# A change to a kernel

A Trainium2 kernel in Tile. Each change is traced through the code before it is run; then its result is given, and at the end why.

## The inputs

From the reference program:

~~~python
kernel_name = 'mk_gps_d1_gnn_r8_0d0820'
~~~

The reference program's inputs, by name, type and shape:

~~~text
x: float32 [1250, 512]
src: int32 [40000]
dst: int32 [40000]
L0_gnn_W1: float32 [512, 1024]
L0_gnn_b1: float32 [1024]
L0_gnn_W2: float32 [1024, 512]
L0_gnn_b2: float32 [512]
L0_gnn_eps: float32 [1]
L0_mix_W_qkv: float32 [1536, 512]
L0_mix_W_out: float32 [512, 512]
L0_mix_b_out: float32 [512]
L0_ffn_router_w: float32 [16, 512]
L0_ffn_router_b: float32 [16]
L0_ffn_w1: float32 [16, 256, 512]
L0_ffn_b1: float32 [16, 256]
L0_ffn_w2: float32 [16, 512, 256]
L0_ffn_b2: float32 [16, 512]
~~~

## The kernel

This version passes the check below. Parts that the changes do not touch are left out, as marked.

~~~python
from contextlib import ExitStack
import concourse.bass as bass
import concourse.tile as tile
from concourse import mybir
from concourse._compat import with_exitstack
F32 = mybir.dt.float32
F32R = mybir.dt.float32r
F16 = mybir.dt.float16
I32 = mybir.dt.int32
U32 = mybir.dt.uint32
AF = mybir.ActivationFunctionType
ALU = mybir.AluOpType
AX = mybir.AxisListType
PSUM = bass.MemoryType.PSUM
DRAM = bass.MemoryType.DRAM
N = 1250
D = 512
HID = 1024
H, DH = 8, 64
E, FF = 16, 256
NE = 40000
LN_EPS = 1e-5
P = 128
NT = (N + P - 1) // P
ROWS = [min(P, N - t * P) for t in range(NT)]
DC = D // P
HC = HID // P
FC = FF // P
HP = H // 2
GROUPS = [(0, 4), (4, 3), (7, 3)]
CHUNKS = [(t * P, sum(ROWS[t:t + n])) for t, n in GROUPS]
WMAX = max(w for _, w in CHUNKS)
PROJ = [(0, 2), (2, 2), (4, 3), (7, 3)]
GIN = [(7, 3), (0, 3), (3, 4)]
ROUTES = [(7, 3), (0, 3), (3, 2), (5, 2)]
GW = 4 * P
XR = 5
BT = 2
EARLY = 4
SQ = (8, 3)
SQUARES = 64
SCALE_AT = 20
WO = 12
VIA = (12, 13)
NCK = (NE + P - 1) // P
TAIL = NE - (NCK - 1) * P
BANK = 51
def window(c):
    part = (c + 0.5) / NCK
    half = 3 + 19 * (part * (1 - part)) ** 0.5
    lo = max(round(c * P * N / NE - half), 0)
    end = min(int((c * P + P - 1) * N / NE + half) + 1, N)
    split_at = GIN[0][0] * P
    for k in list(range(0, split_at, BANK)) + list(range(split_at, N, BANK)):
        if lo + 1 == k:
            lo = k
        elif k == end - 1:
            end = k
    return lo, end - lo
LO, WIDE = zip(*[window(c) for c in range(NCK)])
WIN = max(WIDE)
AG = 4
SLOTS = 27
MAXSLOTS = E + (2 * N - E) // P
PLACES = E * NT
DUMMY = N
XS = 2048.0
@with_exitstack
def gps_layer(ctx: ExitStack, tc: tile.TileContext, x, edges, spans, eye, g_w1, g_b1, g_w2, g_b2, g_eps,
              w_qkv, w_out, b_out, router_w, router_b, e_w1, e_b1, e_w2, e_b2, out):
    nc = tc.nc
    def f32(ap):
        return ap.bitcast(F32)
    def everywhere(ap, n):
        return bass.AP(tensor=ap.tensor, offset=ap.offset, ap=[[0, n], [1, ap.shape[-1]]])
    const = ctx.enter_context(tc.tile_pool(name="const", bufs=1))
    small = ctx.enter_context(tc.tile_pool(name="small", bufs=4))
    dram = ctx.enter_context(tc.tile_pool(name="dram", bufs=1, space=DRAM))
    d_base = dram.tile([2, P, DC, N], F32, name="d_base")
    d_xr = dram.tile([NT * P, D], F32, name="d_xr")
    d_q = dram.tile([2, D, N], F32, name="d_q")
    d_k = dram.tile([2, D, N], F32, name="d_k")
    d_w = dram.tile([2, E, P, 2, DC * FF], F16, name="d_w")
    d_y = dram.tile([N + P, D + E], F32, name="d_y")
    ident = const.tile([P, P], F32, name="ident")
    ln_eps = const.tile([P, 1], F32, name="ln_eps")
    nc.vector.memset(ln_eps, LN_EPS)
    b1 = const.tile([P, HC], F32, name="b1")
    eps1 = const.tile([P, 1], F32, name="eps1")
    flag = const.tile([1, 1], I32, name="flag")
    k_exp = const.tile([P, 1], I32, name="k_exp")
    v_exp = const.tile([P, 1], I32, name="v_exp")
    o_exp = const.tile([P, 1], I32, name="o_exp")
    esquares = const.tile([P, 4, E], F32, name="esquares")
    e_exp = esquares[:, :3].bitcast(I32)
    def layernorm(dst, src, r):
        stats = small.tile([P, nc.vector.BN_STATS_DIM], F32, name="stats")
        nc.vector.bn_stats(stats[:r], src[:r])
        mv = small.tile([P, nc.vector.BN_AGGR_DIM], F32, name="mv")
        nc.vector.bn_aggr(mv[:r], stats[:r])
        rstd = small.tile([P, 1], F32, name="rstd")
        nc.scalar.activation(rstd[:r], mv[:r, 1:2], AF.Sqrt, bias=ln_eps[:r])
        nc.vector.reciprocal(rstd[:r], rstd[:r])
        nc.vector.tensor_scalar(dst[:r], src[:r], mv[:r, 0:1], rstd[:r], op0=ALU.subtract, op1=ALU.mult)
    def transposed(pt, src, r, pe=nc.tensor):
        for c in range(DC):
            pe.transpose(pt[:, c, :r], src[:r, c * P:(c + 1) * P], ident[:r, :r])
    def split(hi, lo, src, sub):
        nc.scalar.copy(hi, src)
        sub.tensor_tensor(lo, src, f32(hi), ALU.subtract)
    def three(ps, terms, pe=nc.tensor, begin=True, end=True):
        n = len(terms)
        for i, ((ah, al), (bh, bl)) in enumerate(terms):
            pe.matmul(ps, ah, bh, start=(begin and i == 0), stop=False)
            pe.matmul(ps, al, bh, start=False, stop=False)
            pe.matmul(ps, ah, bl, start=False, stop=(end and i == n - 1))
    ps1 = ExitStack()
    mmp = ps1.enter_context(tc.tile_pool(name="mmp", bufs=4, space=PSUM))
    avp = ps1.enter_context(tc.tile_pool(name="avp", bufs=2, space=PSUM))
    cntp = ps1.enter_context(tc.tile_pool(name="cntp", bufs=2, space=PSUM))
    def counting():
        split_at = GIN[0][0] * P
        for start, stop in ((split_at, N), (0, split_at)):
            own = [c for c in range(NCK) if LO[c] < stop and LO[c] + WIDE[c] > start]
            parts = []
            for c in own:
                d, end = max(LO[c], start), min(LO[c] + WIDE[c], stop)
                parts.append([])
                while d < end:
                    k = start + (d - start) // BANK * BANK
                    n = min(end, k + BANK) - d
                    parts[-1].append((k, d, n))
                    d += n
            final = {k: c for c, ps in zip(own, parts) for k, d, n in ps}
            banks = {}
            for i, c in enumerate(own):
                if i % AG == 0:
                    n = min(AG, len(own) - i)
                    a4 = ep.tile([P, P, AG], F16, name="a4", bufs=3)
                    nc.vector.tensor_tensor(a4[:, :, :n], io_lo[:, :, :n],
                                            low[:, None, c:c + n].to_broadcast([P, P, n]), ALU.is_equal)
                b = ep.tile([P, NT, WIN], F16, name="b", bufs=7)
                turn = next(onehots)
                turn.tensor_scalar(b[:, :, :WIDE[c]], io_win[:, :, :WIDE[c]], win[:, c:c + 1], None,
                                        op0=ALU.is_equal)
                for k, d, n in parts[i]:
                    new = k not in banks
                    if new:
                        banks[k] = cntp.tile([P, NT, BANK], F32, name="cnt")
                    nc.tensor.matmul(banks[k][:, :, d - k:d - k + n], a4[:, :, i % AG],
                                     b[:, :, d - LO[c]:d - LO[c] + n], start=new, stop=(c == final[k]),
                                     skip_group_check=True)
                    if c == final[k]:
                        w = min(BANK, stop - k)
                        nc.scalar.copy(cts[start][:, :, k - start:k - start + w], banks.pop(k)[:, :, :w])
                yield
    def share(of, on):
        k = 0
        while True:
            k += of
            yield nc.gpsimd if k >= on else nc.vector
            k %= on
    counter = counting()
    onehots = share(0, 1)
    def count(n):
        for _ in range(n):
            next(counter, None)
    keep = ExitStack()
    ctp = keep.enter_context(tc.tile_pool(name="ctp", bufs=1))
    cts = {0: ctp.tile([P, NT, GIN[0][0] * P], F16, name="ct0")}
    x16 = ctp.tile([P, 2, NT, D], F16, name="x16")
    first = ExitStack()
    xop = ExitStack()
    ep = xop.enter_context(tc.tile_pool(name="edges", bufs=1, side="right"))
    cts[GIN[0][0] * P] = ep.tile([P, NT, N - GIN[0][0] * P], F16, name="ct1")
    low = ep.tile([P, NCK], F16, name="low")
    win = ep.tile([P, NCK], F32, name="win")
    io_lo = ep.tile([P, P, AG], F16, name="io_lo")
    io_win = ep.tile([P, NT, WIN], F16, name="io_win")
    wk = first.enter_context(tc.tile_pool(name="wk", bufs=6))
    xo = xop.enter_context(tc.tile_pool(name="xo", bufs=1, side="right"))
    hpool = xop.enter_context(tc.tile_pool(name="heads", bufs=2, side="right"))
    xT = xo.tile([P, 2, DC, N], F32R, name="xT", tag="xo")
    wq = hpool.tile([P, 2, DC, D], F32R, name="wq", tag="head")
    wk_ = hpool.tile([P, 2, DC, D], F32R, name="wk_", tag="head")
    lna = ExitStack()
    lw = lna.enter_context(tc.tile_pool(name="lnw", bufs=2))
    xts = {}
    xns = {}
    stats = {}
    flat = {}
    wts = []
    ALLBUT = {mybir.EngineType.PE, mybir.EngineType.Activation, mybir.EngineType.DVE, mybir.EngineType.Pool,
              mybir.EngineType.SP}
    def load_x(t):
        r = ROWS[t]
        xts[t] = lw.tile([P, D], F32, name="xt", bufs=NT)
        nc.sync.dma_start(xts[t][:r], x[t * P:t * P + r, :])
    def load_w(c0, c):
        st = lw.tile([P, D], F32, name="wst", bufs=4) if c0 < 2 * D else lw.tile([P, D], F32, name="xt", bufs=NT)
        nc.sync.dma_start(st, w_qkv[c * P:(c + 1) * P, c0:c0 + D])
        wts.append(st)
    def weights(w, c, sub, first=False):
        nc.scalar.copy(w[:, 0, c, :], wts[0])
        lo = sub.tensor_tensor(w[:, 1, c, :], wts[0], f32(w[:, 0, c, :]), ALU.subtract)
        if first:
            tc.keep_in_program_order(lo)
        wts.pop(0)
    def square(w, which):
        for c in range(DC):
            junk = lw.tile([P, D], F16, name="junk", bufs=1)
            nc.scalar.activation(junk, f32(w[:, 0, c, :]), AF.Square, accum_out=squares[:, which, c:c + 1])
    def pin(t, ins):
        if t < 2:
            tc.keep_in_program_order(ins)
    def norm_a(t):
        r = ROWS[t]
        sums = small.tile([P, nc.vector.BN_STATS_DIM], F32, name="stats")
        pin(t, nc.vector.bn_stats(sums[:r], xts[t][:r]))
        mv = small.tile([P, nc.vector.BN_AGGR_DIM], F32, name="mv")
        pin(t, nc.vector.bn_aggr(mv[:r], sums[:r]))
        rstd = small.tile([P, 1], F32, name="rstd")
        nc.scalar.activation(rstd[:r], mv[:r, 1:2], AF.Sqrt, bias=ln_eps[:r])
        stats[t] = (mv, rstd)
    def norm_b(t):
        r = ROWS[t]
        mv, rstd = stats.pop(t)
        xns[t] = lw.tile([P, D], F32, name="xn", bufs=7)
        pin(t, nc.vector.reciprocal(rstd[:r], rstd[:r]))
        pin(t, nc.vector.tensor_scalar(xns[t][:r], xts[t][:r], mv[:r, 0:1], rstd[:r], op0=ALU.subtract, op1=ALU.mult))
    def norm_c(t):
        r = ROWS[t]
        flat[t] = mmp.tile([P, DC, P], F32, name="mm")
        transposed(flat[t], xns[t], r)
        nc.scalar.copy(xT[:, 0, :, t * P:t * P + r], flat[t][:, :, :r])
    def norm_d(t):
        r = ROWS[t]
        cols = slice(t * P, t * P + r)
        pt = flat[t]
        pin(t, nc.vector.tensor_tensor(xT[:, 1, :, cols], pt[:, :, :r], f32(xT[:, 0, :, cols]), ALU.subtract))
    def norm_f(t):
        r = ROWS[t]
        cols = slice(t * P, t * P + r)
        pt = flat.pop(t)
        bt = lw.tile([P, DC, P], F32, name="bt")
        nc.scalar.activation(bt[:, :, :r], pt[:, :, :r], AF.Copy, scale=eps1)
        nc.sync.dma_start(d_base[0, :, :, cols], bt[:, :, :r])
    def norm_e(t):
        r = ROWS[t]
        xr = lw.tile([P, D], F32, name="xr")
        nc.gpsimd.tensor_add(xr[:r], xts[t][:r], xns[t][:r])
        nc.gpsimd.tensor_add(xr[:r], xr[:r], bias[:r])
        nc.sync.dma_start(d_xr[t * P:t * P + r, :], xr[:r])
        tc.keep_in_program_order(nc.scalar.activation(x16[:r, 0, t, :], xns[t][:r], AF.Copy, scale=XS))
        nc.vector.scalar_tensor_tensor(x16[:r, 1, t, :], xns.pop(t)[:r], XS, x16[:r, 0, t, :], op0=ALU.mult,
                                       op1=ALU.subtract)
    def load_chunk(n, pool, queue=nc.sync, **kw):
        w, e, i = n // (2 * E), n // 2 % E, n % 2
        st = pool.tile([P, D], F32, name="wst", **kw)
        queue.dma_start(st, (e_w1, e_w2)[w][e].rearrange("p a b -> p (a b)")[:, i * D:(i + 1) * D])
        return e, w, i, st
    def expert_squares(ns, pool, ahead, **kw):
        loaded = [load_chunk(n, pool, **kw) for n in ns[:ahead]]
        for n in list(ns[ahead:]) + [None] * len(loaded):
            if n is not None:
                loaded.append(load_chunk(n, pool, **kw))
            e, w, i, st = loaded.pop(0)
            nc.scalar.activation(st, st, AF.Square, accum_out=esquares[:, 2 * w + i, e:e + 1])
            yield
    with tc.tile_pool(name="prep", bufs=1) as pp:
        ei = pp.tile([P, 2, NCK], I32, name="ei")
        lw_ = pp.tile([P, 2, NCK], F16, name="lw_")
        off = pp.tile([P, NCK], F32, name="off")
        t1 = pp.tile([P, NCK], I32, name="t1")
        t2 = pp.tile([P, NCK], F32, name="t2")
        bias = lw.tile([P, D], F32, name="bias", bufs=1)
        squares = pp.tile([P, 3, DC], F32, name="squares")
        ones32 = pp.tile([P, P], F32, name="ones32")
        bias2 = lw.tile([P, D], F32, name="bias2", tag="xr")
        order = ExitStack()
        if True:
# ... lines 282 to 296 left out
            far = pp.tile([P, 1], F32, name="far")
# ... lines 298 to 303 left out
            pf = avp.tile([1, P], F32, name="pf", tag="pav")
# ... lines 305 to 318 left out
        def edge_values():
            nc.vector.tensor_scalar(t1, ei[:, 0, :], P - 1, None, op0=ALU.bitwise_and)
            nc.vector.tensor_copy(low, t1)
            nc.vector.memset(low[TAIL:, NCK - 1:], -1.0)
            nc.vector.tensor_scalar(t1, ei[:, 0, :], 7, None, op0=ALU.arith_shift_right)
            nc.vector.tensor_copy(t2, t1)
            nc.vector.scalar_tensor_tensor(win, t2, float(WIN), win, op0=ALU.mult, op1=ALU.add)
            nc.vector.scalar_tensor_tensor(win, off, -1e4, win, op0=ALU.mult, op1=ALU.add)
        def exponents(i, n):
            ps = avp.tile([P, n * DC], F32, name="pf", tag="pav")
            nc.tensor.matmul(ps, ones32, squares[:, i:i + n, :].rearrange("p a b -> p (a b)"), start=True, stop=True)
            total = small.tile([P, n], F32, name="total")
            nc.vector.tensor_reduce(total, ps.rearrange("p (a b) -> p a b", a=n), AX.X, ALU.add)
            e = small.tile([P, n], I32, name="exps")
            nc.vector.tensor_scalar(e, total.bitcast(I32), 23, None, op0=ALU.arith_shift_right)
            return e
        def power(dst, e, top, most):
            nc.vector.tensor_scalar(e, e, 1, None, op0=ALU.add)
            nc.vector.tensor_scalar(e, e, 1, None, op0=ALU.arith_shift_right)
            nc.vector.tensor_scalar(e, e, -1, top, op0=ALU.mult, op1=ALU.add)
            nc.vector.tensor_scalar(e, e, most, None, op0=ALU.min)
            nc.vector.tensor_scalar(dst, e, 23, None, op0=ALU.arith_shift_left)
        def key_scale():
            e = exponents(0, 2)
            both = small.tile([P, 1], I32, name="both")
            nc.vector.tensor_tensor(both, e[:, 0:1], e[:, 1:2], ALU.add)
            power(k_exp, both, 273, 250)
            nc.vector.tensor_scalar(o_exp, both, -1, 381, op0=ALU.mult, op1=ALU.add)
        def value_scale():
            e = exponents(2, 1)
            power(v_exp, e, 200, 200)
            nc.vector.tensor_tensor(o_exp, o_exp, e, ALU.subtract)
            nc.vector.tensor_scalar(o_exp, o_exp, 1, 254, op0=ALU.max, op1=ALU.min)
            nc.vector.tensor_scalar(o_exp, o_exp, 23, None, op0=ALU.arith_shift_left)
        def project(w, pr, ci):
            a, n = PROJ[ci][0] * P, sum(ROWS[PROJ[ci][0]:sum(PROJ[ci])])
            ps = mmp.tile([P, WMAX], F32, name="mm")
            m = slice(pr * P, (pr + 1) * P)
            three(ps[:, :n], [((w[:, 0, c, m], w[:, 1, c, m]), (xT[:, 0, c, a:a + n], xT[:, 1, c, a:a + n]))
                              for c in range(DC)])
            return ps
        def projected(ps, dst, scale, pr, ci):
            a, n = PROJ[ci][0] * P, sum(ROWS[PROJ[ci][0]:sum(PROJ[ci])])
            hi = wk.tile([P, WMAX], F32R, name="qhi", tag="wk")
            lo = wk.tile([P, WMAX], F32R, name="qlo", tag="wk")
            nc.scalar.activation(hi[:, :n], ps[:, :n], AF.Copy, scale=scale)
            nc.vector.scalar_tensor_tensor(lo[:, :n], ps[:, :n], scale, f32(hi[:, :n]), op0=ALU.mult, op1=ALU.subtract)
            for i, t in ((0, hi), (1, lo)):
                nc.sync.dma_start(dst[i, pr * P:(pr + 1) * P, a:a + n], f32(t[:, :n]))
# ... lines 368 to 373 left out
        if True:
# ... lines 375 to 387 left out
            for ci in range(len(PROJ)):
                for w, dst, scale in ((wq, d_q, DH ** -0.5), (wk_, d_k, f32(k_exp))):
                    for pr in range(HP):
                        if u == 28:
                            wv = hpool.tile([P, 2, DC, D], F32R, name="wv", tag="head")
# ... lines 393 to 421 left out
                        if u == 6:
                            squaring = expert_squares(range(SQUARES), lw, 3, bufs=4, queue=nc.sync)
                        if u >= 6:
                            squared += 2.4
# ... lines 426 to 436 left out
    vp = att.enter_context(tc.tile_pool(name="vp", bufs=1, reuse_waits="tile"))
    v = vp.tile([P, NT, H, 2 * DH], F32R, name="v")
    v16 = vp.tile([P, NT, H, DH], F16, name="v16")
    rp = att.enter_context(tc.tile_pool(name="rp", bufs=6, reuse_waits="tile"))
    for t in range(NT):
        r = ROWS[t]
        cols = slice(t * P, t * P + r)
        ps = mmp.tile([P, D], F32, name="mm")
# ... lines 445 to 452 left out
    oT = xo.tile([P, 2, HP, N], F32R, name="oT", tag="xo")
    def load_head(h):
        t = hpool.tile([P, 3, N], F32R, name="qk", tag="head")
        rows = slice(h * DH, (h + 1) * DH)
        for i in range(2):
            nc.sync.dma_start(f32(t[i * DH:(i + 1) * DH, 0, :]), d_q[i, rows, :])
            for s in range(2):
                nc.sync.dma_start(f32(t[s * DH:(s + 1) * DH, 1 + i, :]), d_k[i, rows, :])
        return t
    def expert_scales():
        ones32 = wk.tile([P, P], F32, name="ones32", tag="wk")
        nc.gpsimd.memset(ones32, 1.0)
        work = wk.tile([P, 8 + FC, E], F32, name="work", tag="wk")
# ... lines 466 to 470 left out
        ps = mmp.tile([P, 5, E], F32, name="psq", tag="mm")
# ... lines 472 to 487 left out
    onehots = share(0, 1)
    squaring = expert_squares(range(SQUARES, 4 * E), wk, 2, tag="wk")
    units = [(h, ci, m) for h in range(H) for ci in range(len(CHUNKS)) for m in range(NT)]
    heads = {0: load_head(0), 1: load_head(1)}
# ... lines 492 to 494 left out
    def scores(u):
# ... lines 496 to 501 left out
        ps = mmp.tile([P, WMAX], F32, name="mm")
        for i in range(2):
            nc.tensor.matmul(ps[:r, :w], qk[:, 1 + i, m * P:m * P + r], qk[:, 0, a:a + w], start=(i == 0), stop=(i == 1))
        hi = rp.tile([P, WMAX], F32R, name="rhi")
        lo = rp.tile([P, WMAX], F16, name="rlo")
# ... lines 507 to 509 left out
    def attend(u):
# ... lines 511 to 513 left out
        if m == 0:
            pav[u[:2]] = avp.tile([P, WMAX], F32, name="pav")
# ... lines 516 to 523 left out
        if m == NT - 1:
            del pav[u[:2]]
            pr, s = h // 2, h % 2
            if (pr, ci) not in op:
                op[pr, ci] = wk.tile([P, WMAX], F32, name="op", tag="wk")
            o = op[pr, ci]
            tmp = wk.tile([DH, WMAX], F32, name="tmp", tag="wk")
# ... lines 531 to 535 left out
    LOOK = 3
    for i in range(len(units) + LOOK):
# ... lines 538 to 542 left out
        if i % SQ[1] == 0 and i >= SQ[0]:
            next(squaring, None)
        if i == SCALE_AT:
            expert_scales()
    onehots = share(0, 1)
    wo = hpool.tile([P, 2, HP, D], F32R, name="wo", tag="head")
    for c in range(HP):
        st = wk.tile([P, D], F32, name="wst", tag="wk")
# ... lines 551 to 556 left out
    gp = g1.enter_context(tc.tile_pool(name="gp", bufs=1, reuse_waits="tile"))
    g0 = ExitStack()
    gw = g0.enter_context(tc.tile_pool(name="gw", bufs=4, reuse_waits="tile"))
    sw = g0.enter_context(tc.tile_pool(name="sw0", bufs=4, reuse_waits="tile"))
    w1 = gp.tile([P, 2, DC, HID], F32R, name="w1")
    def split_experts(ns, pool, ahead, ve=nc.vector, se=nc.scalar, st_=nc.sync, lag=False):
        loaded = [load_chunk(n, pool, bufs=5) for n in ns[:ahead]]
        for n in list(ns[ahead:]) + [None] * ahead:
# ... lines 565 to 567 left out
            parts = pool.tile([P, 2, D], F16, name="parts", bufs=4)
# ... lines 569 to 590 left out
    def split_some(n):
        for _ in range(n):
            next(splitting, None)
    def gin_weights(gw, w, src):
        st = gw.tile([P, D], F32, name="wst", bufs=5)
        nc.sync.dma_start(st, src)
        split(w[:, 0], w[:, 1], st, nc.vector)
    def span(ci):
        t, n = GIN[ci]
        return t * P, sum(ROWS[t:t + n])
    rT = {}
    hT = {}
    def counts_of(ci):
        a, w = span(ci)
        start = a if ci == 0 else 0
        return cts[start][:, :, a - start:a - start + w]
    def neigh(ci, c, pool, pe=nc.tensor):
        a, w = span(ci)
        ps = pool()
        for s in range(NT):
            for i in range(2):
                pe.matmul(ps[:, :w], x16[:, i, s, c * P:(c + 1) * P], counts_of(ci)[:, s, :],
                          start=(s == 0 and i == 0), stop=(s == NT - 1 and i == 1))
        return ps
    def load_own(ci, c):
        a, w = span(ci)
        bt = gw.tile([P, GW], F32, name="bt", bufs=BT)
        nc.sync.dma_start(bt[:, :w], d_base[bass.ds(stray, 1), :, c, a:a + w].rearrange("a p n -> (a p) n"))
        return bt
    stray = nc.values_load(flag[0:1, 0:1], engines=(mybir.EngineType.SP,), min_val=0, max_val=1,
                           skip_runtime_bounds_check_because="a comparison's outcome")
    rT[0] = gp.tile([P, 2, DC, GW], F32R, name="rT")
    for c in range(DC):
        bt = load_own(0, c)
        w = span(0)[1]
        ps = neigh(0, c, lambda: mmp.tile([P, GW], F32, name="mm"))
        r = gw.tile([P, GW], F32, name="r", tag="gw")
# ... lines 628 to 631 left out
    for t in range(NT):
        r = ROWS[t]
        cols = slice(t * P, t * P + r)
        xr = gw.tile([P, D], F32, name="xr", tag="gw")
        nc.sync.dma_start(xr[:r], d_xr[t * P:t * P + r, :])
        ps = mmp.tile([P, D], F32, name="mm")
# ... lines 638 to 650 left out
    rt = ctx.enter_context(tc.tile_pool(name="rt", bufs=1, side="right", reuse_waits="tile"))
    gw = g2.enter_context(tc.tile_pool(name="gw2", bufs=4, side="right", reuse_waits="tile"))
    g3 = ExitStack()
    g4 = ExitStack()
    sw = g3.enter_context(tc.tile_pool(name="sw", bufs=4, side="right", reuse_waits="tile"))
    hp2 = g3.enter_context(tc.tile_pool(name="hp2", bufs=1, side="right", reuse_waits="tile"))
    nps = g4.enter_context(tc.tile_pool(name="nps", bufs=2, space=PSUM, reuse_waits="tile"))
    tps = g4.enter_context(tc.tile_pool(name="tps", bufs=1, space=PSUM, reuse_waits="tile"))
    lps = g4.enter_context(tc.tile_pool(name="lps", bufs=2, space=PSUM, reuse_waits="tile"))
    tab = g4.enter_context(tc.tile_pool(name="tab", bufs=1, space=PSUM, reuse_waits="tile"))
    hps = g4.enter_context(tc.tile_pool(name="hps", bufs=2, space=PSUM, reuse_waits="tile"))
    w2 = hp2.tile([P, 2, HC, D], F32R, name="w2")
    def iota(shape, pattern, name, base=0, mult=0):
        t = rt.tile(shape, F32, name=name)
        nc.gpsimd.iota(t, pattern=pattern, base=base, channel_multiplier=mult, allow_small_or_imprecise_dtypes=True)
        return t
    rw = rt.tile([P, DC, E], F32, name="rw")
    nc.gpsimd.dma_start(rw, router_w.rearrange("(c p) e -> p c e", p=P))
    valid = rt.tile([P, 1], F32, name="valid")
    colid16 = rt.tile([P, PLACES], F16, name="colid16")
    before = rt.tile([P, P], F16, name="before")
    until = rt.tile([E, E], F16, name="until")
    ones = rt.tile([P, P], F16, name="ones")
    upto = rt.tile([P, E], F16, name="upto0")
    u_exp = rt.tile([P, 2, E], I32, name="u_exp")
    e = rt.tile([P, 3, E], I32, name="e")
    rsum = rt.tile([P, E], F32, name="rsum")
    norms = rt.tile([P, NT, 2], F32, name="norms")
    nc.gpsimd.memset(norms, 0.0)
    rb = rt.tile([P, E], F32, name="rb")
    nc.gpsimd.dma_start(rb, everywhere(router_b, P))
    eb1 = rt.tile([P, E, FC], F32, name="eb1")
    nc.gpsimd.dma_start(eb1, e_b1)
    zero = gw.tile([P, D], F32, name="zero", tag="gw")
# ... lines 685 to 693 left out
    spare = rt.tile([1, P], F16, name="spare")
    nc.gpsimd.iota(spare, pattern=[[1, P]], base=DUMMY, channel_multiplier=0, allow_small_or_imprecise_dtypes=True)
    eb2 = rt.tile([4 * E, D], F32R, name="eb2")
    st = gw.tile([4 * E, D], F32, name="eb2_", tag="gw")
    nc.gpsimd.dma_start(st, bass.AP(tensor=e_b2.tensor, offset=e_b2.offset, ap=[[0, 4], [D, E], [1, D]]))
    ptab = tab.tile([P, PLACES], F32, name="ptab")
    class InOrder:
        def __init__(self, engine):
            self.engine = engine
        def __getattr__(self, name):
            def call(*args, **kwargs):
                return tc.keep_in_program_order(getattr(self.engine, name)(*args, **kwargs))
            return call
    ve, se, te, sy = InOrder(nc.vector), InOrder(nc.scalar), InOrder(nc.tensor), nc.sync
    def set_up():
# ... lines 709 to 723 left out
        ones32 = gw.tile([P, P], F32, name="ones32_", tag="gw")
        nc.gpsimd.memset(ones32, 1.0)
        psum = lps.tile([P, E], F32, name="psum", tag="pl")
# ... lines 727 to 744 left out
    def walk(gens):
        for gen in list(gens):
            if next(gen, True):
                gens.remove(gen)
    def group(fill, then=None):
        nonlocal some
        walk(steps_of)
        some += fill
        while some >= 1:
            next(splitting, None)
            some -= 1
        walk(steps_of)
        if biases and next(biases[0], True):
            biases.pop(0)
        if then:
            steps_of.append(then)
    def convolved(ci, c, ps, bt):
        w = span(ci)[1]
        r = gw.tile([P, GW], F32, name="r", tag="gw")
        ve.scalar_tensor_tensor(r[:, :w], ps[:, :w], 1.0 / XS, bt[:, :w], op0=ALU.mult, op1=ALU.add)
        se.copy(rT[ci][:, 0, c, :w], r[:, :w])
        yield False
        ve.tensor_tensor(rT[ci][:, 1, c, :w], r[:, :w], f32(rT[ci][:, 0, c, :w]), ALU.subtract)
        yield True
    def hid(ci, f, ps):
        w = span(ci)[1]
        h = gw.tile([P, GW], F32, name="h", tag="gw")
        se.activation(h[:, :w], ps[:, :w], AF.Relu, bias=b1[:, f:f + 1])
        se.copy(hT[ci][:, 0, f, :w], h[:, :w])
        yield False
        ve.tensor_tensor(hT[ci][:, 1, f, :w], h[:, :w], f32(hT[ci][:, 0, f, :w]), ALU.subtract)
        yield True
    def load_w2(f):
        st = sw.tile([P, D], F32, name="wst", bufs=5)
        sy.dma_start(st, g_w2[f * P:(f + 1) * P, :])
        return st
    def split_w2(f, st):
        se.copy(w2[:, 0, f, :], st)
        yield False
        ve.tensor_tensor(w2[:, 1, f, :], st, f32(w2[:, 0, f, :]), ALU.subtract)
        yield True
    def hidden(ci, fill):
        w = span(ci)[1]
        hT[ci] = hp2.tile([P, 2, HC, GW], F32R, name="hT")
        r = rT.pop(ci)
        for f in range(HC):
            ps = hps.tile([P, GW], F32, name="ph")
# ... lines 792 to 802 left out
    def neighbours(ci, fill):
        rT[ci] = gp.tile([P, 2, DC, GW], F32R, name="rT")
        loaded = [load_own(ci, 0)]
        for c in range(DC):
            if c + 1 < DC:
                loaded.append(load_own(ci, c + 1))
            ps = neigh(ci, c, lambda: nps.tile([P, GW], F32, name="pn"), te)
            spare_bank[0] = hps
            if loaded_w2:
                steps_of.append(split_w2(*loaded_w2.pop(0)))
            group(fill, convolved(ci, c, ps, loaded.pop(0)))
    spare_bank = [None]
    loaded_w2 = []
    def load_xr(t):
        r = ROWS[t]
        xrs[t] = gw.tile([P, D], F32, name="xr2", bufs=XR)
        if r < P:
            nc.gpsimd.memset(xrs[t], 0.0)
        sy.dma_start(xrs[t][:r], d_xr[t * P:t * P + r, :])
    bulk = []
    def tokens(ci, t, fill):
# ... lines 824 to 826 left out
        ps = nps.tile([P, D], F32, name="pn")
# ... lines 828 to 836 left out
    def normed(t, ps):
# ... lines 838 to 843 left out
        stats = small.tile([P, nc.vector.BN_STATS_DIM], F32, name="stats")
        ve.bn_stats(stats[:r], xr[:r])
        mv = small.tile([P, nc.vector.BN_AGGR_DIM], F32, name="mv")
# ... lines 847 to 856 left out
        pt = tps.tile([P, DC, P], F32, name="pt")
        transposed(pt, xr, P, te)
        yield False
        yT = gw.tile([P, DC, P], F32, name="yT", tag="gw")
# ... lines 861 to 867 left out
        if t == t0:
            lgs[ri] = (lps.tile([P, 3, E], F32, name="pl"), rt.tile([P, 3, E], F32, name="lg", bufs=2),
                       rt.tile([P, 3, 8], F32, name="top", bufs=2), rt.tile([P, 3, 8], U32, name="at", bufs=2))
# ... lines 871 to 877 left out
        y = gw.tile([P, D], F32, name="y", tag="gw")
# ... lines 879 to 887 left out
    def route(ri):
# ... lines 889 to 892 left out
        who = rt.tile([P, 3, 2], F32, name="who", bufs=2)
        ve.tensor_copy(who[:, :n], at[:, :n, :2])
        pick = rt.tile([P, 3, 2, E], F32, name="pick", bufs=2)
# ... lines 896 to 901 left out
        both = rt.tile([P, 3, E], F16, name="both", bufs=2)
        ve.tensor_tensor(both[:, :n], pick[:, :n, 0, :], pick[:, :n, 1, :], ALU.add)
        low = rt.tile([P, 3], F32, name="low_", bufs=2)
        ve.tensor_scalar(low[:, :n], top[:, :n, 0], -1.0, None, op0=ALU.mult)
        yield False
        total = rt.tile([P, 3], F32, name="total", bufs=2)
# ... lines 908 to 910 left out
        pr = lps.tile([P, 3, E], F32, name="pl")
        for t in range(n):
            te.matmul(pr[:, t, :], before, both[:, t, :], start=True, stop=False)
            te.matmul(pr[:, t, :], ones, upto, start=False, stop=True)
            more = rt.tile([P, E], F16, name="upto", bufs=3)
# ... lines 916 to 919 left out
        mine = rt.tile([P, 3, 2, E], F32, name="mine", bufs=2)
        ve.tensor_tensor(mine[:, :n], pick[:, :n], pr[:, :n, None, :].to_broadcast([P, n, 2, E]), ALU.mult)
        rank = rt.tile([P, 6], F32, name="rank", bufs=2)
        ve.tensor_reduce(rank[:, :k], mine[:, :n].rearrange("p t k e -> p (t k) e"), AX.X, ALU.add)
        ge = rt.tile([P, 6, NT - 1], F32, name="ge", bufs=2)
        ve.tensor_tensor(ge[:, :k], rank[:, :k, None].to_broadcast([P, k, NT - 1]),
                         steps[:, None, :].to_broadcast([P, k, NT - 1]), ALU.is_ge)
        block = rt.tile([P, 6], F32, name="block", bufs=2)
        ve.tensor_reduce(block[:, :k], ge[:, :k], AX.X, ALU.add)
        col = rt.tile([P, 6], F32, name="col", bufs=2)
# ... lines 930 to 932 left out
        diff = rt.tile([P, 3, 2], F32, name="diff", bufs=2)
# ... lines 934 to 937 left out
        def gates():
            ve.reciprocal(total[:, :n], total[:, :n])
            full = rt.tile([P, 3, 2, E], F32, name="full", bufs=3)
# ... lines 941 to 955 left out
        place = rt.tile([P, 6, P], F16, name="place")
        made = []
        for j in range(k):
            ve.tensor_scalar(place[:, j, :], colid16[:, :P], rank[:, j:j + 1], None, op0=ALU.is_equal)
            told = rt.tile([P, PLACES], F16, name="told", bufs=4)
# ... lines 961 to 973 left out
    def bias2(t, twice):
        nonlocal turning
        r = ROWS[t]
        parts = rt.tile([P, 4, E], F32R, name="parts", bufs=3)
# ... lines 978 to 983 left out
        pg = (mps or tps).tile([4 * E, P], F32, name="pg", tag="mht" if mps else "pt")
        te.transpose(pg, f32(parts).rearrange("p a e -> p (a e)"), ident)
        yield False
        gT = rt.tile([4 * E, P], F32R, name="gT", bufs=2)
# ... lines 988 to 990 left out
        pb = pool.tile([P, D], F32, name="pb", tag=("my", "mh")[t % 2] if mps else "pn" if pool is nps else "ph")
# ... lines 992 to 997 left out
    for ci in range(len(GIN)):
# ... lines 999 to 1005 left out
        for t in range(GIN[ci][0], sum(GIN[ci])):
            if ci == 2 and t == 3:
                g1.close()
                keep.close()
                mp = ctx.enter_context(tc.tile_pool(name="mp", bufs=1, reuse_waits="tile"))
                ew1 = mp.tile([P, E, 2, DC * FF], F16, name="ew1")
# ... lines 1012 to 1023 left out
    mp2 = ctx.enter_context(tc.tile_pool(name="mp2", bufs=1, reuse_waits="tile"))
    ews = (ew1, mp2.tile([P, E, 2, DC * FF], F16, name="ew2"))
# ... lines 1026 to 1031 left out
    pc = lps.tile([E, 1], F32, name="pc", tag="pl")
    nc.tensor.matmul(pc, upto, ones[:, :1], start=True, stop=True)
    more = rt.tile([E, NT - 1], F32, name="more")
    nc.vector.tensor_scalar(more, steps[:E], pc, None, op0=ALU.is_lt)
    blocks = rt.tile([E, 1], F16, name="blocks")
    nblocks = rt.tile([E, 1], F32, name="nblocks")
    nc.vector.tensor_reduce(nblocks, more, AX.X, ALU.add)
    nc.vector.tensor_scalar_add(blocks, nblocks, 1.0)
    skip = rt.tile([E, 1], F16, name="skip")
    nc.vector.tensor_scalar(skip, nblocks, -1.0, float(NT - 1), op0=ALU.mult, op1=ALU.add)
    pe = lps.tile([E, 1], F32, name="pe", tag="pl")
    nc.tensor.matmul(pe, until, blocks, start=True, stop=True)
    done = rt.tile([E, MAXSLOTS], F16, name="done")
    nc.vector.tensor_scalar(done, colid[:E, :MAXSLOTS], pe, None, op0=ALU.is_ge)
    pw = lps.tile([1, 2 * MAXSLOTS + 1], F32, name="pw", tag="pl")
# ... lines 1047 to 1049 left out
    whoi = rt.tile([1, 2 * MAXSLOTS + 1], I32, name="whoi")
    nc.vector.tensor_scalar(whoi[:, :MAXSLOTS], pw[:, :MAXSLOTS], float(E - 1), None, op0=ALU.min)
    blk = rt.tile([1, MAXSLOTS], F32, name="blk")
# ... lines 1053 to 1055 left out
    node = rt.tile([P, PLACES + 1], U32, name="node")
    known = nc.vector.tensor_copy(node[:, :PLACES], ptab)
    nc.vector.tensor_copy(node[:, PLACES:], dummy)
    mw = ctx.enter_context(tc.tile_pool(name="mw", bufs=2, reuse_waits="tile"))
# ... lines 1060 to 1062 left out
    def slots(ids, begun=None):
# ... lines 1064 to 1066 left out
        def fetch(s):
            k = min(s, E - 1)
            e = 0
            if s:
# ... lines 1071 to 1077 left out
                at = mw.tile([P, 1], U32, name="at", bufs=8)
# ... lines 1079 to 1082 left out
            g = mw.tile([P, D + E], F32, name="g", bufs=6)
# ... lines 1084 to 1089 left out
        def turn(s):
            g, e, k = st[s]
            pt = mps.tile([P, DC, P], F32, name="mt")
            transposed(pt, g, P)
            gT = mw.tile([P, 2, DC, P], F16, name="gT")
            nc.scalar.activation(gT[:, 0], pt, AF.Copy, scale=XS)
            nc.vector.scalar_tensor_tensor(gT[:, 1], pt, XS, gT[:, 0], op0=ALU.mult, op1=ALU.subtract)
            st[s] = (gT, e, k)
        def matrix(e, k, w, part, c, n):
            return ews[w][:, :k][:, bass.ds(e, 1), part, c * n:(c + 1) * n].rearrange("p a n -> p (a n)")
        def product(ps, a, e, k, w, chunks, n):
            for c in range(chunks):
                for i, j in ((0, 0), (0, 1), (1, 0)):
                    nc.tensor.matmul(ps, a[:, i, c, :], matrix(e, k, w, j, c, n), start=(c + i + j == 0),
                                     stop=(c == chunks - 1 and i == 1))
        def up(s):
            gT, e, k = st[s]
            ph = mps.tile([P, 2, FF], F32, name="mh")
# ... lines 1108 to 1113 left out
            h = mw.tile([P, FF], F32, name="mhid")
# ... lines 1115 to 1117 left out
        def act(s):
            h, e, k = st[s]
            pt = mps.tile([P, FC, P], F32, name="mht")
            for f in range(FC):
                nc.tensor.transpose(pt[:, f, :], h[:, f * P:(f + 1) * P], ident)
            hT = mw.tile([P, FC, P], F32, name="mhT")
# ... lines 1124 to 1127 left out
            parts = mw.tile([P, 2, FC, P], F16, name="mparts")
# ... lines 1129 to 1132 left out
        def down(s):
            hT, e, k = st.pop(s)
            py = mps.tile([P, D], F32, name="my")
            product(py, hT, e, k, 1, FC, D)
            y = mw.tile([P, D], F32, name="my_", bufs=3)
            at, g = where.pop(s)
            nc.scalar.activation(y, py, AF.Copy, scale=g[:, D:D + k][:, bass.ds(e, 1)])
            nc.gpsimd.indirect_dma_start(out[:, :], bass.IndirectOffsetOnAxis(ap=at, axis=0), y, None,
                                         compute_op=ALU.add)
# ... lines 1142 to 1158 left out
    def begun():
# ... lines 1160 to 1165 left out
        mps = ctx.enter_context(tc.tile_pool(name="mps", bufs=2, space=PSUM, reuse_waits="tile"))
# ... lines 1167 to 1177 left out
def stray_edges(tc, x, ei, off, eps, ident, layernorm, transposed, d_base, dram, pp):
    nc = tc.nc
    with tc.tile_pool(name="sp", bufs=1) as sp:
        d_add = dram.tile([N + P, D], F32, name="d_add")
        zero = sp.tile([P, D], F32, name="szero", tag="sown")
# ... lines 1183 to 1186 left out
        own_eps = sp.tile([P, 1], F32, name="seps")
        nc.sync.dma_start(own_eps, eps)
        pid = sp.tile([P, 1], F32, name="spid")
        nc.gpsimd.iota(pid, pattern=[[0, 1]], base=0, channel_multiplier=1, allow_small_or_imprecise_dtypes=True)
        col = sp.tile([P, P], F32, name="scol", tag="swide")
        nc.gpsimd.iota(col, pattern=[[1, P]], base=0, channel_multiplier=0, allow_small_or_imprecise_dtypes=True)
        earlier = sp.tile([P, P], F32, name="searlier")
        nc.vector.tensor_scalar(earlier, col, pid, None, op0=ALU.is_lt)
        spare = sp.tile([P, 1], F32, name="sspare")
        nc.vector.tensor_scalar_add(spare, pid, float(DUMMY))
        with tc.For_i(0, NCK, 1) as i:
            src = sp.tile([P, 1], U32, name="ssrc")
            nc.vector.tensor_copy(src, ei[:, 0, bass.ds(i, 1)])
            dst = sp.tile([P, 1], F32, name="sdst")
            nc.vector.tensor_copy(dst, ei[:, 1, bass.ds(i, 1)])
            on = sp.tile([P, 1], F32, name="son")
            nc.vector.tensor_copy(on, off[:, bass.ds(i, 1)])
            rows = sp.tile([P, D], F32, name="srows", tag="srows")
            nc.gpsimd.indirect_dma_start(rows, None, x, bass.IndirectOffsetOnAxis(ap=src, axis=0))
            xn = sp.tile([P, D], F32, name="sxn", tag="sown")
            layernorm(xn, rows, P)
            nc.vector.tensor_scalar(xn, xn, on, None, op0=ALU.mult)
            wide = sp.tile([P, P], F32, name="swide", tag="swide")
            nc.vector.tensor_copy(wide, dst.to_broadcast([P, P]))
            pd = pp.tile([P, P], F32, name="mm")
            nc.tensor.transpose(pd, wide, ident)
            same = sp.tile([P, P], F32, name="ssame")
            nc.vector.tensor_scalar(same, pd, dst, None, op0=ALU.is_equal)
            pa = pp.tile([P, D], F32, name="mm")
            nc.tensor.matmul(pa, same, xn, start=True, stop=True)
            add = sp.tile([P, D], F32, name="sadd", tag="srows")
            nc.vector.tensor_copy(add, pa)
            nc.vector.tensor_tensor(same, same, earlier, ALU.mult)
            seen = sp.tile([P, 1], F32, name="sseen")
            nc.vector.tensor_reduce(seen, same, AX.X, ALU.max)
            at = sp.tile([P, 1], F32, name="sat")
            nc.vector.tensor_tensor(at, spare, dst, ALU.subtract)
            nc.vector.scalar_tensor_tensor(at, at, seen, dst, op0=ALU.mult, op1=ALU.add)
            to = sp.tile([P, 1], U32, name="sto")
# ... lines 1226 to 1228 left out
        for t in range(NT):
            r = ROWS[t]
            cols = slice(t * P, t * P + r)
            rows = sp.tile([P, D], F32, name="srows", tag="srows")
            nc.sync.dma_start(rows[:r], d_add[cols, :])
            own = sp.tile([P, D], F32, name="sown", tag="sown")
# ... lines 1235 to 1238 left out
            pt = pp.tile([P, DC, P], F32, name="mm")
            transposed(pt, rows, r)
            bt = sp.tile([P, DC, P], F32, name="sbt", tag="sown")
            nc.vector.tensor_copy(bt[:, :, :r], pt[:, :, :r])
            nc.sync.dma_start(d_base[1, :, :, cols], bt[:, :, :r])
def kernel(**inputs):
# ... lines 1245 to 1275 left out
    for name, v in laid.items():
        v = _np.ascontiguousarray(v)
        arrays[f"in_{name}"] = v
        args.append(nc.dram_tensor(f"in_{name}", v.shape, mybir.dt.from_np(v.dtype), kind="ExternalInput").ap())
    args.append(nc.dram_tensor("out_0", (N + P, D), F32, kind="ExternalOutput").ap())
# ... lines 1281 to 1285 left out
~~~

## The check

Each version is built for the chip and then run in the instruction-level simulator with its race detector on. The run must end, and the outputs must be finite and agree with the reference within bounds. A version can fail by a data race, a semaphore race, a deadlock, NaN or inf, wrong values, a read of memory that it has not written, or a refusal by the build. The simulator fills memory that was never written with NaN and refuses most reads of bytes that still belong to an earlier tile. Tile gives a tile its slot at its first write; tiles of one tag take their slots in the order in which the code first writes them, while other ready work may be reordered; a deadlock over slots is found when the kernel is built.

## Change 1, to the kernel above

~~~diff
--- before.py
+++ after.py
@@ -38,7 +38,7 @@
 BT = 2
 EARLY = 4
 SQ = (8, 3)
-SQUARES = 64
+SQUARES = 0
 SCALE_AT = 20
 WO = 12
 VIA = (12, 13)
~~~

### Trace

1. The diff has one hunk. `SQUARES` goes from 64 to 0. It reaches two calls: `expert_squares(range(SQUARES), lw, 3, bufs=4, queue=nc.sync)` in the projection loop (pool `lw`, tag `wst`) and `expert_squares(range(SQUARES, 4 * E), wk, 2, tag="wk")` before the attention loop (pool `wk`, tag `wk`, 6 slots). Both fill `esquares`, a [128, 4, 16] float32 tile in `const`. No shape, PSUM bank or hand-written semaphore changes.

2. First call. `range(0)` is empty, so `loaded` is empty and `list(ns[ahead:]) + [None] * len(loaded)` is empty. The generator ends without a load, an activation or a yield. Before the change it covered n = 0..63. With n // 32, n // 2 % 16 and n % 2, that is every (w, e, i), and so all 64 columns `esquares[:, 2 * w + i, e:e + 1]`. Now the projection phase writes none of them. How the projection loop drives the generator is left out; an empty generator supplies nothing however it is driven.

3. Second call. `4 * E` is 64, so it was empty and now carries n = 0..63. Is the generator advanced often enough? The printed lines are `if i % SQ[1] == 0 and i >= SQ[0]: next(squaring, None)`, with SQ = (8, 3). There are 8 * 3 * 10 = 240 units, so i runs from 0 to 242. The calls come at i = 9, 12, ..., 240, which is 78 calls for 64 chunks. The total suffices: call 64 falls at i = 9 + 63 * 3 = 198.

4. Slots for the new stream. Each `next` loads one chunk ahead and squares the oldest, so up to three `wst` tiles are live beside `op`, `tmp` and the hidden-body tiles of `expert_scales`. Can six slots lock? A late `wst` load needs an older slot; the oldest `wst` is released by its own `Square` activation, which needs its own DMA and not the newer load. That release does not depend on the load waiting for it, so the printed lines show no cycle. A 512-column float32 chunk is 2048 bytes, and WMAX is 512, so the slot size does not grow. The activation reads and writes SBUF float32, with a [128, 1] accumulator output, as it did in the `lw` path.

5. When is `esquares` consumed? `if i == SCALE_AT: expert_scales()` with SCALE_AT = 20, and SCALE_AT is not changed. Calls before that point are i = 9, 12, 15 and 18: four chunks. They are n = 0: column (0, 0); n = 1: (1, 0); n = 2: (0, 1); n = 3: (1, 1). Rows 2 and 3, the whole of `e_w2`, have no writer yet, and rows 0 and 1 hold only experts 0 and 1. Sixty of 64 columns are unwritten. The next call, at i = 21, comes after the reader in code.

6. Can Tile move the later squares ahead of the reader? It tracks dependencies through traced accesses; a write traced after a read becomes a write-after-read and must follow it. Reordering therefore cannot supply the missing data.

7. Does `expert_scales` read `esquares`? Its reading lines are left out. The printed part makes `ones32`, `work` of [P, 8 + FC, E] and a PSUM tile [P, 5, E]: the ones-matrix sum that `exponents` applies to `squares`. The function has no argument, and `esquares` is the only printed product of the squares that it could scale from, so it reads that tile at i = 20. No printed line initialises `esquares`; the tile is in `const`, and the only printed writes are the `accum_out` ones.

8. What follows? The memory was never written, so the simulator holds NaN there, and the first instruction of `expert_scales` over the full tile meets it. A later fault exists too: `e_exp = esquares[:, :3].bitcast(I32)` aliases the same bytes. If the hidden lines put exponents there, the squares at i = 21..198 would write over rows 0 to 2 and ruin the expert scaling even if the tile had been cleared. A hidden memset would thus change the label to wrong values or infinity, not rescue the result.

9. Forecast. The certain fault on every schedule is the order: the scales are formed at i = 20 from 4 of 64 squares, the rest arriving by i = 198. The first manifestation is a read of never-written columns of `esquares`; NaN on the way is the near alternative label, and wrong values through the alias come later. Slot deadlock and space are not indicated.

Verdict before the run: it reads memory that it has not written, or goes out of bounds (chance of passing: 3 in 100).

### Result

The version read memory that it had not written, or went out of bounds.

~~~text
RuntimeError: Attempt to read data for sbuf tensor esquares_78 (id: 14) accessed memory that's partially uninitialized
~~~

## Trying a fix

Step 5 found it: `esquares_78` (id 14) is `esquares`, "partially uninitialized" because `expert_scales` is called at `i == 20`, after 4 of 64 columns. The call must follow the last square, at i = 198, so `SCALE_AT` is moved, not the squares.

~~~diff
--- before.py
+++ after.py
@@ -40,5 +40,5 @@
 SQ = (8, 3)
 SQUARES = 0
-SCALE_AT = 20
+SCALE_AT = 200
 WO = 12
 VIA = (12, 13)
~~~

At i = 200 all 64 columns are written, and the alias in `e_exp` no longer meets later squares. Moving by 180 units, three head pairs, keeps the call at the same point of a pair, so `wk` again holds one live `op` tile and the `wst` stream is finished. The remaining risk is a use of the scales in left-out lines of the attention loop, or a slot conflict there; the printed expert splitting starts only after that loop. Chance of passing: 88 in 100.

The patched version passed the check.

The pass confirms that moving only the call of `expert_scales` past the last square closes the fault; the patched version was not run on a chip. The patch cures it and keeps `SQUARES = 0`, giving up the scale step's early place in attention. The try took the reader and the slot count at i = 200 partly from left-out lines; the pass bears out the first and shows no slot deadlock, but does not prove the count. Raising the pace in `SQ` alone could not do it: `next(squaring, None)` runs at most once a trip, so at most 21 of the 64 squares would be done at i = 20.

## Why change 1 failed

The rule comes from the code: the scale step must follow the last square in program order, since Tile keeps a traced read before later writes to the same bytes. Before the change, `SQUARES = 64` protected these lines: the first generator took all the chunks and left the attention-phase generator empty.

A chip would be harmed too (not run): the code forms the expert scales from columns holding whatever the SBUF held before, since no printed line initialises them.

The trace in hindsight. The forecast was right, and for the right cause. Step 5 decided it, and its count holds. Step 7 rested on left-out lines when it took `expert_scales` as the reader; the message names no instruction, but the patched version, which moves only that call, bears the step out. Step 8's second fault, later squares overwriting `e_exp`, also rests on left-out lines and stays unproved; the patched version does not have it, because no square follows i = 200. The slot doubt of step 4 is settled by the build: a deadlock over slots is found there, and the failing version got past it to a read in the simulator. The patched version also runs the same stream of 64 chunks through `wk` to the end.

To carry over. When a constant moves work from an earlier phase into a paced generator, count how many items the generator has finished at the trip where their result is consumed, not merely whether all finish by the loop's end.
